# Causal masking in the attention score path: mask constants, score matmuls, row-maximum step and exponential

A Trainium2 kernel in raw Bass, reviewed for correctness before it was run.

## The reference

~~~python
import numpy as np
import jax
import jax.numpy as jnp
def _softmax(x, axis=-1):
    return jax.nn.softmax(x, axis=axis)
def _gelu(x):
    return jax.nn.gelu(x, approximate=True)
def _silu(x):
    return jax.nn.silu(x)
def _sigmoid(x):
    return jax.nn.sigmoid(x)
def _layernorm(x, axis=-1, eps=1e-05):
    m = jnp.mean(x, axis=axis, keepdims=True)
    v = jnp.var(x, axis=axis, keepdims=True)
    return (x - m) / jnp.sqrt(v + eps)
def _scatter_add(tgt, idx, src, axis=0):
    return tgt.at[idx].add(src)
def _segment_sum(src, seg, n):
    return jax.ops.segment_sum(src, seg, n)
kernel_name = 'mk_decoder_postln_d1_seqx_r4_9bbc1a'
def setup_inputs(seed: int=0):
    np.random.seed(seed)
    _w = jnp.asarray
    def _rec_inputs():
        import jax
        import jax.numpy as jnp
        _rk = jax.random.key(seed)
        x = 7.22e-05 + 1 * jax.random.normal(jax.random.fold_in(_rk, 1), (8, 256, 512), jnp.float32)
        _lenS = 256 - jax.random.randint(jax.random.fold_in(_rk, 7), (8,), 0, max(1, 256 // 4) + 1, jnp.int32)
        _lenS2 = 256 - jax.random.randint(jax.random.fold_in(_rk, 8), (8,), 0, max(1, 256 // 4) + 1, jnp.int32)
        _ctx_512P = jax.random.normal(jax.random.fold_in(_rk, 11), (8, 16, 128), jnp.float32)
        _ctx_512c = jax.random.dirichlet(jax.random.fold_in(_rk, 511), 0.3 * jnp.ones((16,), jnp.float32), (8, 256))
        _ctx_512t = jnp.einsum('bsk,bkd->bsd', _ctx_512c, _ctx_512P)
        _ctx_512t = _ctx_512t * jax.lax.rsqrt(jnp.mean(jnp.square(_ctx_512t)) + 1e-12) * 0.953939
        ctx_512 = -0.000514642 + 1.00011 * (_ctx_512t + 0.3 * jax.random.normal(jax.random.fold_in(_rk, 611), (8, 256, 128), jnp.float32))
        return (x, ctx_512)
    x, ctx_512 = _rec_inputs()
    def _L0_attn_setup():
        import math
        import jax, jax.numpy as jnp
        import numpy as np
        N_EMBD = 512
        N_HEAD = 16
        N_KV_HEAD = 4
        HEAD_DIM = N_EMBD // N_HEAD
        GROUP = N_HEAD // N_KV_HEAD
        key = jax.random.key(seed)
        ks = jax.random.split(key, 6)
        B, T = (2, 512)
        s = 1.0 / math.sqrt(N_EMBD)
        x = jax.random.normal(ks[0], (B, T, N_EMBD), dtype=jnp.float32)
        Wq = jax.random.normal(ks[1], (N_EMBD, N_HEAD * HEAD_DIM), dtype=jnp.float32) * s
        Wk = jax.random.normal(ks[2], (N_EMBD, N_KV_HEAD * HEAD_DIM), dtype=jnp.float32) * s
        Wv = jax.random.normal(ks[3], (N_EMBD, N_KV_HEAD * HEAD_DIM), dtype=jnp.float32) * s
        Wo = jax.random.normal(ks[4], (N_EMBD, N_EMBD), dtype=jnp.float32) * s
        return {'x': x, 'Wq': Wq, 'Wk': Wk, 'Wv': Wv, 'Wo': Wo}
    _L0_attn_all = _L0_attn_setup()
    _L0_attn_in = {k: v for k, v in _L0_attn_all.items() if k in ('Wq', 'Wk', 'Wv', 'Wo')}
    del _L0_attn_all
    def _L0_xattn_setup():
        import jax, jax.numpy as jnp
        import numpy as np
        B, S, H, NH, L = (2, 512, 512, 16, 128)
        HD = H // NH
        key = jax.random.key(seed)
        k1, k2, k3, k4, k5 = jax.random.split(key, 5)
        scale = 0.02
        return {'q': jax.random.normal(k1, (B, S, H), dtype=jnp.float32), 'latent_kv': jax.random.normal(k2, (B, S, L), dtype=jnp.float32), 'Wq': jax.random.normal(k3, (H, H), dtype=jnp.float32) * scale, 'Wkv_expand': jax.random.normal(k4, (2 * H, L), dtype=jnp.float32) * scale, 'Wout': jax.random.normal(k5, (H, H), dtype=jnp.float32) * scale}
    _L0_xattn_all = _L0_xattn_setup()
    _L0_xattn_in = {k: v for k, v in _L0_xattn_all.items() if k in ('Wq', 'Wkv_expand', 'Wout')}
    del _L0_xattn_all
    def _L0_ffn_setup():
        import jax, jax.numpy as jnp
        import numpy as np
        import math
        B, S, D = (2, 512, 512)
        P = 4
        PW = 2
        L = 2
        STD = 0.02
        EPS = 1e-05
        def _layer_norm(x, g, b):
            m = jnp.mean(x, axis=-1, keepdims=True)
            v = jnp.mean(jnp.square(x - m), axis=-1, keepdims=True)
            return (x - m) * jax.lax.rsqrt(v + EPS) * g + b
        key = jax.random.key(seed)
        ks = jax.random.split(key, 16)
        n = lambda k, shape: jax.random.normal(k, shape, dtype=jnp.float32) * STD
        inp = {'x': jax.random.normal(ks[0], (B, S, D), dtype=jnp.float32), 'amp_w': n(ks[1], (D, D)), 'amp_b': jnp.zeros((D,), jnp.float32), 'ph_w': n(ks[2], (D, D)), 'ph_b': jnp.zeros((D,), jnp.float32), 'ent_w': n(ks[3], (L, D, P * D)), 'ent_b': jnp.zeros((L, P * D), jnp.float32), 'ent_pw': n(ks[4], (L, P * D, D)), 'ent_pb': jnp.zeros((L, D), jnp.float32), 'path_w': n(ks[5], (L, PW, D, D)), 'path_b': jnp.zeros((L, PW, D), jnp.float32), 'phase': jax.random.normal(ks[6], (L, PW, D), dtype=jnp.float32), 'ln3_g': jnp.ones((L, D), jnp.float32), 'ln3_b': jnp.zeros((L, D), jnp.float32), 'ln4_g': jnp.ones((L, D), jnp.float32), 'ln4_b': jnp.zeros((L, D), jnp.float32)}
        return inp
    _L0_ffn_all = _L0_ffn_setup()
    _L0_ffn_in = {k: v for k, v in _L0_ffn_all.items() if k in ('amp_w', 'amp_b', 'ph_w', 'ph_b', 'ent_w', 'ent_b', 'ent_pw', 'ent_pb', 'path_w', 'path_b', 'phase', 'ln3_g', 'ln3_b', 'ln4_g', 'ln4_b')}
    del _L0_ffn_all
    return {'x': x, 'ctx_512': ctx_512, 'L0_attn_Wq': _L0_attn_in['Wq'], 'L0_attn_Wk': _L0_attn_in['Wk'], 'L0_attn_Wv': _L0_attn_in['Wv'], 'L0_attn_Wo': _L0_attn_in['Wo'], 'L0_xattn_Wq': _L0_xattn_in['Wq'], 'L0_xattn_Wkv_expand': _L0_xattn_in['Wkv_expand'], 'L0_xattn_Wout': _L0_xattn_in['Wout'], 'L0_ffn_amp_w': _L0_ffn_in['amp_w'], 'L0_ffn_amp_b': _L0_ffn_in['amp_b'], 'L0_ffn_ph_w': _L0_ffn_in['ph_w'], 'L0_ffn_ph_b': _L0_ffn_in['ph_b'], 'L0_ffn_ent_w': _L0_ffn_in['ent_w'], 'L0_ffn_ent_b': _L0_ffn_in['ent_b'], 'L0_ffn_ent_pw': _L0_ffn_in['ent_pw'], 'L0_ffn_ent_pb': _L0_ffn_in['ent_pb'], 'L0_ffn_path_w': _L0_ffn_in['path_w'], 'L0_ffn_path_b': _L0_ffn_in['path_b'], 'L0_ffn_phase': _L0_ffn_in['phase'], 'L0_ffn_ln3_g': _L0_ffn_in['ln3_g'], 'L0_ffn_ln3_b': _L0_ffn_in['ln3_b'], 'L0_ffn_ln4_g': _L0_ffn_in['ln4_g'], 'L0_ffn_ln4_b': _L0_ffn_in['ln4_b']}
def reference(x, ctx_512, L0_attn_Wq, L0_attn_Wk, L0_attn_Wv, L0_attn_Wo, L0_xattn_Wq, L0_xattn_Wkv_expand, L0_xattn_Wout, L0_ffn_amp_w, L0_ffn_amp_b, L0_ffn_ph_w, L0_ffn_ph_b, L0_ffn_ent_w, L0_ffn_ent_b, L0_ffn_ent_pw, L0_ffn_ent_pb, L0_ffn_path_w, L0_ffn_path_b, L0_ffn_phase, L0_ffn_ln3_g, L0_ffn_ln3_b, L0_ffn_ln4_g, L0_ffn_ln4_b):
    import jax
    import jax.numpy as jnp
    def _L0_attn_ref(x, Wq, Wk, Wv, Wo):
        import math
        import jax, jax.numpy as jnp
        import numpy as np
        N_EMBD = 512
        N_HEAD = 16
        N_KV_HEAD = 4
        HEAD_DIM = N_EMBD // N_HEAD
        GROUP = N_HEAD // N_KV_HEAD
        B, T, _ = x.shape
        q = (x @ Wq).reshape(B, T, N_HEAD, HEAD_DIM).transpose(0, 2, 1, 3)
        k = (x @ Wk).reshape(B, T, N_KV_HEAD, HEAD_DIM).transpose(0, 2, 1, 3)
        v = (x @ Wv).reshape(B, T, N_KV_HEAD, HEAD_DIM).transpose(0, 2, 1, 3)
        k = jnp.repeat(k, GROUP, axis=1)
        v = jnp.repeat(v, GROUP, axis=1)
        scale = 1.0 / math.sqrt(HEAD_DIM)
        att = jnp.einsum('bhqd,bhkd->bhqk', q, k) * scale
        causal = jnp.tril(jnp.ones((T, T), dtype=bool))
        att = jnp.where(causal[None, None], att, -jnp.inf)
        att = jax.nn.softmax(att, axis=-1)
        y = jnp.einsum('bhqk,bhkd->bhqd', att, v)
        y = y.transpose(0, 2, 1, 3).reshape(B, T, N_EMBD)
        return y @ Wo
    def _L0_xattn_ref(q, latent_kv, Wq, Wkv_expand, Wout):
        import jax, jax.numpy as jnp
        import numpy as np
        B, S, H, NH, L = (2, 512, 512, 16, 128)
        HD = H // NH
        b, sq, _ = q.shape
        sk = latent_kv.shape[1]
        qp = q @ Wq.T
        kv = latent_kv @ Wkv_expand.T
        k, v = jnp.split(kv, 2, axis=-1)
        qh = qp.reshape(b, sq, NH, HD).transpose(0, 2, 1, 3)
        kh = k.reshape(b, sk, NH, HD).transpose(0, 2, 1, 3)
        vh = v.reshape(b, sk, NH, HD).transpose(0, 2, 1, 3)
        inv_sqrt_d = 1.0 / jnp.sqrt(jnp.float32(HD))
        scores = jnp.einsum('bhqd,bhkd->bhqk', qh, kh) * inv_sqrt_d
        causal = jnp.tril(jnp.ones((sq, sk), dtype=bool))
        scores = jnp.where(causal, scores, jnp.finfo(scores.dtype).min)
        attn = jax.nn.softmax(scores, axis=-1)
        out = jnp.einsum('bhqk,bhkd->bhqd', attn, vh)
        out = out.transpose(0, 2, 1, 3).reshape(b, sq, H)
        return out @ Wout.T
    def _L0_ffn_ref(x, amp_w, amp_b, ph_w, ph_b, ent_w, ent_b, ent_pw, ent_pb, path_w, path_b, phase, ln3_g, ln3_b, ln4_g, ln4_b):
        import jax, jax.numpy as jnp
        import numpy as np
        import math
        B, S, D = (2, 512, 512)
        P = 4
        PW = 2
        L = 2
        STD = 0.02
        EPS = 1e-05
        def _layer_norm(x, g, b):
            m = jnp.mean(x, axis=-1, keepdims=True)
            v = jnp.mean(jnp.square(x - m), axis=-1, keepdims=True)
            return (x - m) * jax.lax.rsqrt(v + EPS) * g + b
        amp = jax.nn.sigmoid(x @ amp_w + amp_b)
        ph = jnp.tanh(x @ ph_w + ph_b) * math.pi
        h = (jnp.cos(ph) + jnp.sin(ph)) * amp
        for l in range(L):
            e = h @ ent_w[l] + ent_b[l]
            ent = e @ ent_pw[l] + ent_pb[l]
            h = _layer_norm(h + ent, ln3_g[l], ln3_b[l])
            t = jnp.einsum('bsd,pdf->pbsf', h, path_w[l]) + path_b[l][:, None, None, :]
            mod = jnp.cos(phase[l]) + jnp.sin(phase[l])
            interf = jnp.sum(t * mod[:, None, None, :], axis=0)
            h = _layer_norm(h + interf, ln4_g[l], ln4_b[l])
        return h
    x = _layernorm(x + _L0_attn_ref(x, L0_attn_Wq, L0_attn_Wk, L0_attn_Wv, L0_attn_Wo), axis=-1)
    x = _layernorm(x + _L0_xattn_ref(x, ctx_512, L0_xattn_Wq, L0_xattn_Wkv_expand, L0_xattn_Wout), axis=-1)
    x = _layernorm(x + _L0_ffn_ref(x, L0_ffn_amp_w, L0_ffn_amp_b, L0_ffn_ph_w, L0_ffn_ph_b, L0_ffn_ent_w, L0_ffn_ent_b, L0_ffn_ent_pw, L0_ffn_ent_pb, L0_ffn_path_w, L0_ffn_path_b, L0_ffn_phase, L0_ffn_ln3_g, L0_ffn_ln3_b, L0_ffn_ln4_g, L0_ffn_ln4_b), axis=-1)
    return x
_drawn_inputs = setup_inputs
def setup_inputs(seed=0):
    import zlib
    import numpy as np
    out = dict(_drawn_inputs(seed))
    spreads = {'L0_ffn_amp_b': (0.0, 0.1),
     'L0_ffn_ph_b': (0.0, 0.1),
     'L0_ffn_ent_b': (0.0, 0.1),
     'L0_ffn_ent_pb': (0.0, 0.1),
     'L0_ffn_path_b': (0.0, 0.1),
     'L0_ffn_ln3_g': (1.0, 0.2),
     'L0_ffn_ln3_b': (0.0, 0.1),
     'L0_ffn_ln4_g': (1.0, 0.2),
     'L0_ffn_ln4_b': (0.0, 0.1)}
    factors = {'L0_xattn_Wq': 21.679}
    for name, (base, spread) in spreads.items():
        noise = np.random.default_rng([zlib.crc32(name.encode()), seed]).standard_normal(out[name].shape)
        drawn = base * np.exp(spread * noise) if base else spread * noise
        out[name] = jnp.asarray(drawn.astype(out[name].dtype))
    for name, factor in factors.items():
        out[name] = (out[name] * factor).astype(out[name].dtype)
    return out
~~~

## The kernel before

This version passed the check below.

Parts that the change does not touch are left out, as marked.

~~~python
from contextlib import ExitStack
import concourse.bass as bass
from concourse import mybir
F32 = mybir.dt.float32
F32R = mybir.dt.float32r
BF16 = mybir.dt.bfloat16
ALU = mybir.AluOpType
ACT = mybir.ActivationFunctionType
AX = mybir.AxisListType
P = 128
B, S, D = 8, 256, 512
L = 128
NH, HD = 16, 32
NKV = 4
KT = D // P
TT = S // P
HG = P // HD
NG = NH // HG
EW = 4 * D
ET = EW // P
NL, NP = 2, 2
BT = 4
NB = B * S // (BT * P)
EPS = 1e-5
SCALE = HD ** -0.5
MASKED = -1e30
SQRT_HALF = 0.5 ** 0.5
PI = 3.141592653589793
N_COLS = 2 * KT + 2 * (2 * NL - 1) * KT
MOD_LINKS = 8
KV = NKV * HD
OFF_K = 0
OFF_V = OFF_K + KT * KV
OFF_Q = OFF_V + KT * KV
OFF_WO = OFF_Q + KT * D
W_ATT = OFF_WO + KT * D
OFF_CKV, OFF_CQ, OFF_COUT = 0, OFF_Q, OFF_WO
OFF_AMP, OFF_PH = 0, KT * D
OFF_ENT = [2 * KT * D, 4 * KT * D]
OFF_PATH = [3 * KT * D, 5 * KT * D]
W_FFN = 6 * KT * D
# ... lines 42 to 86 left out
def wait_alone(eng, sem, value, s_passed):
    eng.wait_ge(sem, value)
    eng.sem_inc(s_passed, 1)
def split_products(t, out, lhs, rhs, kts, first=True, last=True):
    for n, k in enumerate(kts):
        for m, (a, b) in enumerate(((0, 0), (0, 1), (1, 0))):
# ... lines 93 to 95 left out
def build(nc, A):
    with ExitStack() as whole:
        def sem(name):
            return whole.enter_context(nc.semaphore(name))
        def sb(ctx, name, shape, dt=F32):
            return ctx.enter_context(nc.sbuf_tensor(name, shape, dt))
        banks = [whole.enter_context(nc.psum_tensor(f"bank{i}", [P, 512], F32)) for i in range(8)]
# ... lines 103 to 107 left out
        with ExitStack() as ctx:
            W = sb(ctx, "w_ffn", [P, 2, W_FFN], F32R)
            bias = sb(ctx, "stage_bias", [P, 2 * NL, D])
            xT = sb(ctx, "x2T", [P, 2, KT, BT * P], F32R)
            cols = sb(ctx, "cols", [P, N_COLS])
            half_ampb = sb(ctx, "half_ampb", [P, KT])
            with ExitStack() as inner:
                fusion_phase(nc, inner, sb, sem, A, banks, W, bias, x2, xT, cols, half_ampb, ident, s_passed)
            with ExitStack() as inner:
                ffn_phase(nc, inner, sb, sem, A, banks, W, bias, x2, xT, cols, half_ampb, ident, s_passed)
class Turn:
    def __init__(self, before, own, after, base, r=None, stride=0):
        self.before, self.own, self.after = before, own, after
        self.base, self.r, self.stride = base, r, stride
        self.par = base % 2
    def lin(self, per, off=0):
        const = per * self.base + off
        return const if self.r is None else self.r * (per * self.stride) + const
    def groups(self, first, per=1, off=0):
        return self.lin(per * NG, per * (first + 1) + off)
    def steps(self):
        return NG if self.own else 2
    def scored(self, i):
        return self.own is not None
    def turned(self, i):
# ... lines 133 to 167 left out
PROLOGUE = [("sk", 0), ("sq", 0), ("sq", 1)]
SPLIT = ("sk", "sq", "ck", "cq", "x1t")
STACKED = ("sk", "sq", "ck", "cq")
P_BANKS = (3, 4)
T_BANKS, O_BANK = (5, 6), 7
class Products:
# ... lines 174 to 176 left out
    def turn(self, turns):
        rounds = 1 if turns[0].r is None else turns[0].rounds
        made, split = self.made, self.split
        for t in turns:
            t.at, t.hi_at = {}, {}
            for name in t.products():
                self.count(t.at, t.hi_at, name)
        per, per_hi = self.made - made, self.split - split
        assert rounds == 1 or per % 2 == 0
        for t in turns:
            t.per, t.per_hi = per, per_hi
        self.made, self.split = made + rounds * per, split + rounds * per_hi
    def count(self, at, hi_at, name):
        at[name] = self.made
        self.made += 1
        if name[0] in SPLIT:
            self.split += 1
            hi_at[name] = self.split
    def bank(self, t, name):
        return t.at[name] % 2
    def value(self, t, name):
        n = t.at[name] // 2 + 1
        return n if t.r is None else t.r * (t.per // 2) + n
    def tile(self, t, name, banks):
        return banks[P_BANKS[self.bank(t, name)]]
    def wait_free(self, eng, t, name):
        if t.at[name] >= 2:
            n = t.at[name] // 2
            eng.wait_ge(self.drained[self.bank(t, name)], n if t.r is None else t.r * (t.per // 2) + n)
    def wait_full(self, eng, t, name):
# ... lines 207 to 216 left out
LOADS = 3 * 16
def attention_phase(nc, ctx, sb, sem, A, banks, x2, ident, s_const, s_passed):
    W = sb(ctx, "w_att", [P, 2, W_ATT], F32R)
# ... lines 220 to 222 left out
    ctxT = sb(ctx, "ctxT", [P, 2, S], F32R)
    stage = sb(ctx, "stage", [P, HG, 2, S], F32R)
    kstage = sb(ctx, "kstage", [P, 2, 2 * S], F32R)
    K3 = 3 * HD
    q3 = sb(ctx, "q3", [P, NG, HG, S], F32R)
    k3 = sb(ctx, "k3", [P, NG // 2, HG, 2, S], F32R)
    sv = sb(ctx, "sv", [P, 2, TT, KV])
    cv = sb(ctx, "cv", [P, 2, TT, D])
    PW = S // 2 + S
    UNITS = "ABC"
    prob = sb(ctx, "prob", [P, len(UNITS), D])
    probT = sb(ctx, "probT", [P, 2, HG, PW])
    nmax = sb(ctx, "nmax", [P, 2, TT, HG])
    den = sb(ctx, "den", [P, 2, TT, HG])
    rden = sb(ctx, "rden", [P, 2, TT, HG])
    rwide = sb(ctx, "rwide", [P, 2, TT, P])
    rT = sb(ctx, "rT", [P, 2, S])
    o32 = sb(ctx, "o32", [P, 2, S])
    oT = sb(ctx, "oT", [P, 2, 2, NG, S], F32R)
    xres = sb(ctx, "xres", [P, TT, D])
    xb1 = sb(ctx, "xb1", [P, TT, D])
    stats = sb(ctx, "stats", [P, TT, 6])
    mv = sb(ctx, "mv", [P, TT, 2])
    rstd = sb(ctx, "rstd", [P, TT, 2])
    half = sb(ctx, "half", [P, 1])
    ident16 = sb(ctx, "ident16", [P, P], BF16)
    mask16 = sb(ctx, "mask16", [P, HG, P], BF16)
    W_RING = 4
    wraw = sb(ctx, "wraw", [P, W_RING, D])
    s_xT, s_ctx, s_x, s_x1 = sem("s_xT"), sem("s_ctx"), sem("s_x"), sem("s_x1")
    s_x0, s_xh, s_xs = sem("s_x0"), sem("s_xh"), sem("s_xs")
    s_ch, s_cs = sem("s_ch"), sem("s_cs")
    s_qst = [sem(f"s_qst{i}") for i in range(HG)]
    s_kst = sem("s_kst")
    s_S, s_max, s_exp, s_T = sem("s_S"), sem("s_max"), sem("s_exp"), sem("s_T")
    s_cpA, s_cpB = sem("s_cpA"), sem("s_cpB")
    s_rden, s_wide = sem("s_rden"), sem("s_wide_r")
    s_O, s_rT, s_o = sem("s_O"), sem("s_rT"), sem("s_o")
    s_oh, s_os = sem("s_oh"), sem("s_os")
    s_bn, s_agg = sem("s_bn"), sem("s_agg")
    s_var, s_rstd, s_norm = sem("s_var"), sem("s_rstd"), sem("s_norm")
    pr = Products([sem("s1_full0"), sem("s1_full1")], [sem("s1_drained0"), sem("s1_drained1")], sem("s1_hi"))
    pro = Turn(None, None, "self", -1)
    pro.at, pro.hi_at = {}, {}
    for name in PROLOGUE:
        pr.count(pro.at, pro.hi_at, name)
    first = Turn(None, "self", "self", 0)
    selfs = [Turn("self", "self", "self", 1), Turn("self", "self", "self", 2)]
# ... lines 271 to 275 left out
    ROUNDS = (B - 2) // 2
    for ts in ([first], selfs, [last_self], [first_cross], crosses, [last_cross], [flush]):
        for t in ts:
            if len(ts) == 2:
                t.r, t.rounds, t.stride = 0, ROUNDS, 2
        pr.turn(ts)
# ... lines 282 to 295 left out
    U = len(UNITS)
    x2f = x2[:, :, :].rearrange("p t d -> p (t d)")
    raw_at, raw = 0, {}
    for n, width in (("w_k", KT * KV), ("w_q", KT * D), ("w_v", KT * KV), ("w_o", KT * D)):
        raw[n] = x2f[:, raw_at:raw_at + width]
        raw_at += width
    s_wraw = {n: sem(f"s_raw_{n}") for n in raw}
    s_wring = [sem(f"s_wring{i}") for i in range(W_RING)]
    s_whi, s_wlo = sem("s_whi"), sem("s_wlo")
    SELF_PIECES = [(n, off + c, raw[n][:, c:c + D]) for n, off in (("w_k", OFF_K), ("w_q", OFF_Q), ("w_v", OFF_V), ("w_o", OFF_WO))
                   for c in range(0, raw[n].shape[1], D)]
    CROSS_PIECES = [("w_ckv", 0, OFF_CKV)] + [("w_cq", c, OFF_CQ + c * D) for c in range(KT)] + [("w_ckv", 1, OFF_CKV + D)] + \
                   [("w_cout", c, OFF_COUT + c * D) for c in range(KT)]
    KEYS, QUERIES, VALUES, OUTPUTS = 1, 1 + KT, 2 + KT, 2 + 2 * KT
    C_KEYS, C_QUERIES, C_VALUES, C_OUTPUTS = OUTPUTS + 1, OUTPUTS + 1 + KT, OUTPUTS + 2 + KT, OUTPUTS + 2 + 2 * KT
    def split_at(t, i, early):
        if t is first and i < 2 and not early:
            return VALUES + 2 * i, VALUES + 2 * i + 2
        if t is last_self:
            return {(0, False): (OUTPUTS, C_KEYS), (1, False): (C_KEYS, C_KEYS + 2), (2, True): (C_KEYS + 2, C_QUERIES),
                    (3, False): (C_QUERIES, C_VALUES)}.get((i, early), (0, 0))
        if t is first_cross and i >= 2 and not early:
            return C_VALUES + 2 * (i - 2), C_VALUES + 2 * (i - 1)
        return 0, 0
    with nc.Block() as block:
        @block.sync
        def _(q):
# ... lines 323 to 338 left out
            def stack_q(t, name, n):
                kind, i = name
                pr.wait_drained(q, t, name)
                q.sem_inc(s_passed, 1)
                if n.base > 0:
                    wait_alone(q, s_S, n.lin(U * NG, U * (i + 1 - NG)), s_passed)
                for row, part in enumerate((0, 1, 0)):
                    q.dma_start(q3[row:K3:3, i, :, :].bitcast(F32), stage[:, i, part, :].bitcast(F32)).then_inc(s_qst[i], 16)
            def stack_k(t, name, n):
                kind, i = name
                pr.wait_drained(q, t, name)
                q.sem_inc(s_passed, 1)
                if kind == "sk" and n.base > 1:
                    wait_alone(q, s_S, n.lin(U * NG, -U * NG), s_passed)
                if kind == "ck":
                    wait_alone(q, s_S, n.lin(U * NG, U * (2 * i + 2 - NG)), s_passed)
                for row, part in enumerate((0, 0, 1)):
                    rows = slice(row, K3, 3)
                    if kind == "sk":
                        q.dma_start(k3[rows, n.par, :, 1, :].bitcast(F32), kstage[:, part, 0:S].bitcast(F32)).then_inc(s_kst, 16)
                    else:
                        q.dma_start(k3[rows, i, :, :, :].rearrange("p j g s -> p j (g s)").bitcast(F32), kstage[:, part, :].bitcast(F32)).then_inc(s_kst, 16)
            def next_turn(t):
                return Turn(None, None, None, t.base + 1, t.r, t.stride)
            def stack(t, name):
                n = t if name[0] in ("sq", "cq") and name[1] >= 2 else next_turn(t)
# ... lines 365 to 373 left out
            def body(t):
# ... lines 375 to 383 left out
                if t.own == "cross" and t.after == "cross":
                    wait_alone(q, s_cs, t.lin(1, 1 - B), s_passed)
                    q.dma_start(ctx_raw[:, :], ctx_of[t.lin(1, 1 - B)]).then_inc(s_ctx, 16)
                for i in range(t.steps()):
                    for name in t.fillers(i):
                        stack(t, name)
                    if t is last_self and i < 3:
                        for n in range(W_RING + (0, 1, 3)[i], W_RING + (1, 3, 5)[i]):
                            load_piece(n)
                    if t is first_cross and i == 0:
                        load_piece(len(CROSS_PIECES) - 1)
                if t.before == "self" and t.own == "self":
                    wait_alone(q, s_norm, t.lin(TT), s_passed)
                    q.dma_start(xres[:, :, :], x_of[t.lin(1)]).then_inc(s_x, 16)
            every_turn(q, body)
        @block.gpsimd
        def _(g):
            g.memset(ident[:, :], 0.0).then_inc(s_const, 1)
            g.memset(ident16[:, :], 0.0).then_inc(s_const, 1)
            g.memset(mask16[:, :, :], 0.0).then_inc(s_const, 1)
            g.memset(half[:, :], -0.5).then_inc(s_const, 1)
            g.wait_ge(s_const, 4)
            for m in (ident, ident16):
                g.affine_select(out=m[:, :], in_=m[:, :], compare_op=ALU.not_equal, fill=1.0, base=0,
                                pattern=[[-1, P]], channel_multiplier=1).then_inc(s_const, 1)
            g.affine_select(out=mask16[:, :, :], in_=mask16[:, :, :], compare_op=ALU.is_ge, fill=MASKED, base=0,
                            pattern=[[0, HG], [-1, P]], channel_multiplier=1).then_inc(s_const, 1)
            def split(hi, lo, raw, s_h, s_l, n):
                g.tensor_scalar(hi, raw, 1.0, 1.0, ALU.mult, ALU.mult).then_inc(s_h, 1)
                g.wait_ge(s_h, n)
                g.tensor_tensor(lo, raw, hi.bitcast(F32), ALU.subtract).then_inc(s_l, 1)
            def body(t):
                def copies(i):
                    n = t.groups(i)
                    wait_alone(g, s_rden, n, s_passed)
                    src = rden[:, i % 2, :, :].rearrange("p t (j o) -> p t j o", o=1).broadcast_to([P, TT, HG, HD])
                    g.tensor_scalar(rwide[:, i % 2, :, :].rearrange("p t (j d) -> p t j d", j=HG), src, 1.0, 1.0, ALU.mult, ALU.mult).then_inc(s_wide, 1)
                def split_output(i):
                    n = t.groups(i)
                    wait_alone(g, s_o, n, s_passed)
                    par = t.par if i >= 0 else 1 - t.par
                    split(oT[:, par, 0, i % NG, :], oT[:, par, 1, i % NG, :], o32[:, i % 2, :], s_oh, s_os, n)
                def split_x():
                    wait_alone(g, s_xT, t.lin(16, 32), s_passed)
                    split(xT[:, 1 - t.par, 0, :, :], xT[:, 1 - t.par, 1, :, :], xT_raw[:, :, :], s_xh, s_xs, t.lin(1, 1))
# ... lines 429 to 434 left out
                def rstd_of(name):
                    n = t.lin(TT, name[1] + 1 - TT)
                    wait_alone(g, s_agg, n, s_passed)
                    i = name[1]
                    g.tensor_scalar(rstd[:, i, 0:1], mv[:, i, 1:2], EPS, None, ALU.add).then_inc(s_var, 1)
                    g.wait_ge(s_var, n)
                    g.tensor_tensor(rstd[:, i, 1:2], rstd[:, i, 0:1], half[:, :], ALU.pow).then_inc(s_rstd, 1)
# ... lines 442 to 455 left out
        def _(s):
# ... lines 457 to 466 left out
            def hi(t, name, out, scale=1.0):
                pr.wait_full(s, t, name)
                src = pr.tile(t, name, banks)[:, 0:512 if len(out.shape) == 3 else out.shape[1]]
                if len(out.shape) == 3:
                    src = src.rearrange("p (k s) -> p k s", k=KT)
                s.activation(out, src, ACT.Copy, scale=scale).then_inc(pr.s_hi, 1)
            def values(t, name, out):
                pr.wait_full(s, t, name)
                pr.drain(t, name, s.activation(out, pr.tile(t, name, banks)[:, 0:out.shape[1]], ACT.Copy))
            def projection(t, name):
                kind, i = name
                if kind in ("sq", "cq"):
                    uses = t.lin(LOADS, LOADS if i < 2 else 0)
                    if t.base > 0 or (i < 2 and t.base == 0):
                        s.wait_ge(s_qst[i], uses)
                    hi(t, name, stage[:, i, 0, :], SCALE)
                elif kind == "sk":
                    if t.base >= 0:
                        s.wait_ge(s_kst, t.lin(LOADS, LOADS))
                    hi(t, name, kstage[:, 0, 0:S])
# ... lines 487 to 499 left out
                projection(pro, name)
            weights(QUERIES, VALUES)
            def body(t):
                def step(i):
                    if t.turned(i):
                        s.wait_ge(s_T, t.groups(i - 2, U, 1))
                        bank = banks[T_BANKS[(U * (i - 1)) % 2]]
                        s.activation(probT[:, (i - 1) % 2, :, 0:P], bank[:, :].rearrange("p (j q) -> p j q", j=HG), ACT.Copy).then_inc(s_cpA, 1)
                    if not t.scored(i):
                        return
                    for u in range(U):
                        if u and t.turned(i):
                            s.wait_ge(s_T, t.groups(i - 2, U, u + 1))
                        s.wait_ge(s_max, t.groups(i - 1, U, u + 1))
                        heads = range(HG) if u == 0 else range(2 * (u - 1), 2 * u)
                        width, qt = (P, 0) if u == 0 else (S, 1)
                        for c, j in enumerate(heads):
                            ins = s.activation(prob[:, u, c * width:(c + 1) * width], banks[u][:, c * width:(c + 1) * width], ACT.Exp,
                                               bias=nmax[:, i % 2, qt, j:j + 1], accum_out=den[:, i % 2, qt, j:j + 1])
                        ins.then_inc(s_exp, 1)
                for i in range(t.steps()):
                    step(i)
                    weights(*split_at(t, i, True))
                    for name in t.fillers(i):
                        projection(t, name)
                    if t is first_cross and i == 2:
                        pr.wait_full(s, t, ("wo", TT - 1))
                    weights(*split_at(t, i, False))
            every_turn(s, body)
        @block.vector
        def _(v):
            def weights(first, last):
                for n in range(first, last):
                    if n < OUTPUTS:
                        _, off, src = SELF_PIECES[n]
                    else:
                        off, src = CROSS_PIECES[n - OUTPUTS][2], wraw[:, (n - OUTPUTS) % W_RING, :]
                    v.wait_ge(s_whi, n + 1)
                    v.tensor_tensor(W[:, 1, off:off + D], src, W[:, 0, off:off + D].bitcast(F32), ALU.subtract).then_inc(s_wlo, 1)
            def lo(t, name, hi, out, scale=1.0):
                pr.wait_hi(v, t, name)
                src = pr.tile(t, name, banks)[:, 0:512 if len(out.shape) == 3 else out.shape[1]]
                if len(out.shape) == 3:
                    src = src.rearrange("p (k s) -> p k s", k=KT)
                pr.drain(t, name, v.scalar_tensor_tensor(out, src, scale, hi.bitcast(F32), ALU.mult, ALU.subtract))
            def projection(t, name):
                kind, i = name
                if kind in ("sq", "cq"):
                    lo(t, name, stage[:, i, 0, :], stage[:, i, 1, :], SCALE)
                elif kind == "sk":
                    lo(t, name, kstage[:, 0, 0:S], kstage[:, 1, 0:S])
                elif kind == "ck":
                    lo(t, name, kstage[:, 0, :], kstage[:, 1, :])
                elif kind == "x1t":
                    x1T = xT[:, 1 - t.par, :, :, i * P:(i + 1) * P]
                    lo(t, name, x1T[:, 0, :, :], x1T[:, 1, :, :])
            v.wait_ge(s_x0, 1)
            v.tensor_tensor(xT[:, 0, 1, :, :], xT_raw[:, :, :], xT[:, 0, 0, :, :].bitcast(F32), ALU.subtract).then_inc(s_xs, 1)
            weights(0, QUERIES)
            for name in PROLOGUE:
                projection(pro, name)
            weights(QUERIES, VALUES)
            def body(t):
                def maxima(i, u):
                    v.wait_ge(s_S, t.groups(i - 1, U, u + 1))
                    width, qt = (P, 0) if u == 0 else (S, 1)
                    heads = slice(0, HG) if u == 0 else slice(2 * (u - 1), 2 * u)
                    v.tensor_reduce(nmax[:, i % 2, qt, heads], banks[u][:, :].rearrange("p (j k) -> p j k", k=width), AX.X, ALU.max, negate=True).then_inc(s_max, 1)
                def probT_tile(i, u):
                    v.wait_ge(s_T, t.groups(i - 1, U, u + 1))
                    bank = banks[T_BANKS[(U * i + u) % 2]]
                    v.tensor_copy(probT[:, i % 2, 2 * (u - 1):2 * u, P:PW], bank[:, :].rearrange("p (j q) -> p j q", j=2)).then_inc(s_cpB, 1)
                def reciprocals(i):
                    v.wait_ge(s_exp, t.groups(i, U))
                    v.reciprocal(rden[:, i % 2, :, :], den[:, i % 2, :, :]).then_inc(s_rden, 1)
                def output(i):
                    n = t.groups(i)
                    v.wait_ge(s_O, n)
                    bank = banks[O_BANK]
                    v.tensor_copy(rT[:, i % 2, :], bank[:, S:2 * S]).then_inc(s_rT, 1)
                    v.wait_ge(s_rT, n)
                    if t.before or i >= 2:
                        v.wait_ge(s_os, t.groups(i - 2))
                    v.tensor_tensor(o32[:, i % 2, :], bank[:, 0:S], rT[:, i % 2, :], ALU.mult).then_inc(s_o, 1)
                def step(i):
                    if t.scored(i):
                        for u in range(U):
                            maxima(i, u)
# ... lines 588 to 594 left out
                def add_and_measure(name):
# ... lines 596 to 601 left out
                    ins = v.tensor_tensor(xres[:, i, :], pr.tile(t, name, banks)[:, :], xres[:, i, :] if kind == "wo" else out, ALU.add)
# ... lines 603 to 611 left out
                for i in range(t.steps()):
                    step(i)
                    weights(*split_at(t, i, True))
                    ready = None
                    for name in t.fillers(i):
# ... lines 617 to 622 left out
                    if ready:
                        normalise(*ready)
                    weights(*split_at(t, i, False))
            every_turn(v, body)
            v.wait_ge(s_norm, B * 2 * TT)
        @block.tensor
        def _(t_):
            def feature_major(t, name, w, src, kts, at=0):
                pr.wait_free(t_, t, name)
                pr.filled(t, name, split_products(t_, pr.tile(t, name, banks)[:, 0:S], w, src, kts))
            def token_major(t, name, src, w, kts, width):
                pr.wait_free(t_, t, name)
                pr.filled(t, name, split_products(t_, pr.tile(t, name, banks)[:, 0:width], src, w, kts))
            def weight(off, h, row, first_, n):
                return W[:, h, off + row * D + first_:off + row * D + first_ + n]
            def project_out(t, name, off):
# ... lines 639 to 643 left out
                pr.filled(t, name, split_products(t_, pr.tile(t, name, banks)[:, :], lambda h, c: oT[:, par, h, c, i * P:(i + 1) * P],
                                                  lambda h, c: weight(off, h, c, 0, D), range(KT)))
            def projection(t, name):
                kind, i = name
                tok, own, nxt = slice(i * P, (i + 1) * P), t.par, 1 - t.par
                if kind == "sk":
                    t_.wait_ge(s_xs, t.lin(1, 2))
# ... lines 651 to 659 left out
                elif kind == "ck":
# ... lines 661 to 663 left out
                    for g in (0, 1):
                        ins = split_products(t_, pr.tile(t, name, banks)[:, g * S:(g + 1) * S], lambda h, c: weight(OFF_CKV, h, 0, (2 * i + g) * P, P),
                                             lambda h, c: ctxT[:, h, :], [0], first=g == 0)
                    pr.filled(t, name, ins)
                elif kind == "cv":
                    token_major(t, name, lambda h, c: ctxT[:, h, tok], lambda h, c: weight(OFF_CKV, h, 1, 0, D), [0], D)
                elif kind == "wo":
                    project_out(t, name, OFF_WO)
                elif kind == "wout":
                    project_out(t, name, OFF_COUT)
                elif kind == "x1t":
                    if i == 0:
                        t_.wait_ge(s_x1, t.lin(16, 32 - 16 * B))
                    pr.wait_free(t_, t, name)
                    for c in range(KT):
                        ins = t_.transpose(pr.tile(t, name, banks)[:, c * P:(c + 1) * P], xb1[:, i, c * P:(c + 1) * P], ident[:, :])
                    pr.filled(t, name, ins)
            t_.wait_ge(s_xs, 1)
            for name in PROLOGUE:
                t_.wait_ge(s_wlo, KEYS if name[0] == "sk" else QUERIES)
                projection(pro, name)
            t_.wait_ge(s_wlo, VALUES)
            t_.wait_ge(s_const, 7)
            def body(t):
                def scores(i):
                    t_.wait_ge(s_qst[i], t.lin(LOADS, LOADS))
                    if t.own == "self":
                        g = 2 * t.par + 1
                        if i == 0:
                            t_.wait_ge(s_kst, t.lin(LOADS, LOADS))
                    else:
                        g = i
                        if i % 2 == 0:
                            t_.wait_ge(s_kst, t.lin(2 * LOADS, LOADS * (B + i // 2 + 1) - 2 * LOADS * B))
                    kh, qh = k3[0:K3, g // 2, :, g % 2, :], q3[0:K3, i, :, :]
                    for u in range(U):
                        bank = banks[u]
                        if t.turned(i):
                            t_.wait_ge(s_exp, t.groups(i - 2, U, u + 1))
                        if u == 0:
                            t_.matmul(bank[:, :].rearrange("p (j k) -> p j k", j=HG), ident16[:, :], mask16[:, :, :], start=True, stop=False, skip_group_check=True)
                            for j in range(HG):
                                ins = t_.matmul(bank[:, j * P:(j + 1) * P], qh[:, j, 0:P], kh[:, j, 0:P], start=False, stop=j == HG - 1, skip_group_check=True)
                        else:
                            diag = bank[:, :].rearrange("p (j c k) -> p j c k", j=2, c=2)[:, :, 1, :]
                            t_.matmul(diag, ident16[:, :], mask16[:, 0:2, :], start=True, stop=False, skip_group_check=True)
                            for c in (0, 1):
                                j = 2 * (u - 1) + c
                                ins = t_.matmul(bank[:, c * S:(c + 1) * S], qh[:, j, P:S], kh[:, j, :], start=False, stop=c == 1, skip_group_check=True)
                        ins.then_inc(s_S, 1)
                def transposes(i, u):
                    t_.wait_ge(s_exp, t.groups(i - 1, U, u + 1))
                    if u == 2:
                        t_.wait_ge(s_cpA, t.groups(i))
                    elif t.before or i > 0:
                        t_.wait_ge(s_cpB, t.groups(i - 1, 2, u - 1))
                    bank = banks[T_BANKS[(U * i + u) % 2]]
                    for c in range(HG):
                        ins = t_.transpose(bank[:, c * P:(c + 1) * P], prob[:, u, c * P:(c + 1) * P], ident[:, :])
                    ins.then_inc(s_T, 1)
                def outputs(i):
                    n = t.groups(i)
                    bank = banks[O_BANK]
                    g = i % NG
                    own = t.group_kind(i)
                    par = t.par if i >= 0 else 1 - t.par
                    t_.wait_ge(s_cpA, n)
                    t_.wait_ge(s_cpB, t.groups(i, 2))
                    if t.before or i > 0:
                        t_.wait_ge(s_o, t.groups(i - 1))
                    if i == 0:
                        for u in range(TT):
                            pr.wait_drained(t_, t, ("sv" if own == "self" else "cv", u))
                    for kt in range(2):
                        for j in range(HG):
                            v_ = cv[:, par, kt, HD * (HG * g + j):HD * (HG * g + j + 1)] if own == "cross" else sv[:, par, kt, HD * j:HD * (j + 1)]
                            t_.matmul(bank[HD * j:HD * (j + 1), kt * P:S], v_, probT[:, i % 2, j, kt * S:S + kt * P],
                                      start=kt == 0, stop=kt == 1, skip_group_check=True)
                    t_.wait_ge(s_wide, n)
                    for qt in range(TT):
                        ins = t_.transpose(bank[:, S + qt * P:S + (qt + 1) * P], rwide[:, i % 2, qt, :], ident[:, :])
                    ins.then_inc(s_O, 1)
                for i in range(t.steps()):
                    if t.scored(i):
                        scores(i)
                    if t.turned(i):
# ... lines 750 to 764 left out
def fusion_phase(nc, ctx, sb, sem, A, banks, W, bias, x2, xT, cols, half_ampb, ident, s_passed):
    R, HR = 4, 2
# ... lines 767 to 773 left out
    NM = NP * KT
    mod = sb(ctx, "mod", [P, NL * NM])
    turns = sb(ctx, "turns", [P, NL * NM])
    diag = t32[:, :, :].rearrange("p z (c j) -> p (z c) j", j=P)
    pbias = sb(ctx, "pbias", [P, NP, D])
    ebias = sb(ctx, "ebias", [P, D])
# ... lines 780 to 797 left out
    MOD_BANKS = (KT + 1, KT + 2)
    layers = W[:, :, 2 * KT * D:].rearrange("p h (l z c) -> p h l z c", l=NL, z=2)
    gates = W[:, :, 0:2 * KT * D].rearrange("p h (l c) -> p h l c", l=2)
    SUM_LINKS = 3 + 3 * KT
    AUX = 2 * KT
    FIN = 3 * KT
    AHEAD = {s_lo.name: R, s_prod.name: R, s_tile.name: 1, s_acc.name: 1, s_t32.name: 1}
    ahead = lambda s_: AHEAD[s_.name]
    def own(k):
        return slice(k * P, (k + 1) * P)
    with nc.Block() as block:
        @block.sync
# ... lines 810 to 843 left out
        def _(g):
# ... lines 845 to 850 left out
            with g.Fori(0, NL) as l:
                for kt in range(ET):
# ... lines 853 to 861 left out
                    if kt >= 1:
                        g.tensor_tensor(acc[:, :], acc[:, :], prod[:, :], ALU.add).then_inc(s_acc, 1)
        @block.scalar
        def _(s):
# ... lines 866 to 871 left out
            with s.Fori(0, NL) as l:
# ... lines 873 to 878 left out
                for kt in range(ET):
# ... lines 880 to 882 left out
                    else:
                        s.wait_ge(s_tile, l * (ET - 1) + (max(kt - HR + 1, 0) + ahead(s_tile)))
                    s.activation(tile[:, kt % HR, 0, :, :], raw[:, kt % R, :, :], ACT.Copy).then_inc(s_hi, 1)
                    if kt in (1, 3, 5, 7):
# ... lines 887 to 895 left out
        def _(v):
# ... lines 897 to 901 left out
            for i in range(BT):
# ... lines 903 to 905 left out
                if i == 0:
                    M = 1.5 * 2 ** 23
# ... lines 908 to 919 left out
            with v.Fori(0, NL) as l:
                def spread():
                    col = mod[:, :].rearrange("p (l c o) -> p l c o", l=NL, o=1)[:, l, :, :].broadcast_to([P, NM, P])
                    v.wait_ge(s_wlo, l * (2 * KT) + 1)
                    one = ident[:, :].rearrange("p (o j) -> p o j", o=1).broadcast_to([P, NM, P])
                    v.tensor_tensor(diag[:, :, :], one, col, ALU.mult).then_inc(s_diag, 1)
                def path_bias():
                    v.wait_ge(s_small, l * 32 + 32)
# ... lines 928 to 935 left out
                def path(k):
# ... lines 937 to 942 left out
                    if k >= 2:
                        v.wait_ge(s_wlo, l * (2 * KT) + (KT + k - 1))
                    v.tensor_tensor(t32[:, k % 2, :], a[:, 0, :], a[:, 1, :], ALU.add).then_inc(s_t32, 1)
                def gate_lo(n):
                    v.wait_ge(s_whi, l * FIN + (n + 1))
# ... lines 948 to 966 left out
                v.wait_ge(full[KT], l + 2)
                v.tensor_tensor(bias[:, 2 * l, :], banks[KT][:, :], ebias[:, :], ALU.add).then_inc(drained[KT], 1)
                assert links[s_sum.name] == SUM_LINKS, links
        @block.tensor
        def _(t):
# ... lines 972 to 975 left out
            with t.Fori(0, NL) as l:
# ... lines 977 to 997 left out
                t.wait_ge(drained[KT], l + 1)
                t.matmul(banks[KT][:, :], ones[:, :], acc[:, :], start=True, stop=True).then_inc(full[KT], 1)
            t.wait_ge(s_t32, NL * KT + ahead(s_t32))
            t.wait_ge(s_wlo, NL * 2 * KT)
            for name, m, bank in EARLY:
                gate_products(t, banks[bank], W, xT, name, m)
EARLY = [("ph", 0, 6), ("amp", 0, 7)]
# ... lines 1005 to 1008 left out
def ffn_order(last):
    UN = 2 * NL * BT
# ... lines 1011 to 1019 left out
def ffn_phase(nc, ctx, sb, sem, A, banks, W, bias, x2, xT, cols, half_ampb, ident, s_passed):
    BS = BT * P
    UN = 2 * NL * BT
# ... lines 1023 to 1027 left out
    HT = 4
# ... lines 1029 to 1052 left out
    LN = UN + BT
    NORMS = list(range(UN - 1)) + [UN, UN - 1] + [UN + i for i in range(1, BT)]
# ... lines 1055 to 1076 left out
    with nc.Block() as block:
# ... lines 1078 to 1098 left out
        def _(g):
# ... lines 1100 to 1106 left out
            def body(b, plan, last):
                def rstd_of(u):
                    i = u % BT
                    m = b * LN + number[u]
                    wait_alone(g, s_agg, m, s_passed)
                    g.tensor_scalar(rstd[:, i, 0:1], mv[:, i, 1:2], EPS, None, ALU.add).then_inc(s_var, 1)
                    g.wait_ge(s_var, m)
                    g.tensor_tensor(rstd[:, i, 1:2], rstd[:, i, 0:1], nhalf[:, :], ALU.pow).then_inc(s_rstd, 1)
# ... lines 1115 to 1119 left out
                def residual(i):
                    x = x2[:, b * BT + i, :]
                    g.tensor_tensor(x, x, lnb[:, :], ALU.add).then_inc(s_res, 1)
                def last_gain(i):
                    g.wait_ge(s_norm, b * UN + (UN - BT + i + 1))
# ... lines 1125 to 1143 left out
        def _(s):
# ... lines 1145 to 1149 left out
            def gates(k, block):
                for m in range(KT):
# ... lines 1152 to 1156 left out
                    k.wait_drained(("ph", m))
                    s.activation(wave[:, m % 2, :], wave[:, m % 2, :], ACT.Abs, bias=angles[:, 1:2]).then_inc(s_u, 1)
                    s.wait_ge(s_u, n)
                    s.activation(wave[:, m % 2, :], wave[:, m % 2, :], ACT.Sin, bias=angles[:, 0:1], scale=-PI).then_inc(s_sin, 1)
                    k.wait_full(("amp", m))
                    k.drain(("amp", m), s.activation(amp[:, m % 2, :], banks[k.plan.bank(("amp", m))][:, :], ACT.Tanh, bias=half_ampb[:, m:m + 1], scale=0.5))
                    s.wait_ge(s_h0, n)
                    s.activation(hT[:, 0, m, :], wave[:, m % 2, :], ACT.Copy, scale=SQRT_HALF).then_inc(s_h0hi, 1)
            gates(Banks(s, plan_pro, 0), 0)
            def body(b, plan, last):
# ... lines 1167 to 1188 left out
        def _(v):
# ... lines 1190 to 1193 left out
            def h0(k, block, m):
                n = block * KT + (m + 1)
                k.wait_drained(("amp", m))
                v.wait_ge(s_sin, n)
                v.scalar_tensor_tensor(wave[:, m % 2, :], amp[:, m % 2, :], 1.0, wave[:, m % 2, :], ALU.add, ALU.mult).then_inc(s_h0, 1)
                v.wait_ge(s_h0hi, n)
                v.scalar_tensor_tensor(hT[:, 1, m, :], wave[:, m % 2, :], SQRT_HALF, hT[:, 0, m, :].bitcast(F32), ALU.mult, ALU.subtract).then_inc(s_h0lo, 1)
# ... lines 1201 to 1203 left out
            def body(b, plan, last):
# ... lines 1205 to 1224 left out
                def finish(i):
                    n = b * BT + (i + 1)
                    v.wait_ge(s_g, n)
                    v.wait_ge(s_res, n)
                    v.tensor_tensor(y[:, i, :], y[:, i, :], x2[:, b * BT + i, :], ALU.add).then_inc(s_sum, 1)
                    v.wait_ge(s_sum, n)
                    statistics(UN + i)
# ... lines 1232 to 1346 left out
def kernel(**inputs):
# ... lines 1348 to 1351 left out
    A = {n: nc.dram_tensor(f"in_{n}", v.shape, mybir.dt.from_np(v.dtype), kind="ExternalInput").ap() for n, v in arrays.items()}
    A["out"] = nc.dram_tensor("out", (B, S, D), F32, kind="ExternalOutput").ap()
# ... lines 1354 to 1357 left out
~~~

## The change

The causal mask is taken off the tensor engine. Each bank of scores used to begin with a bf16 identity-times-mask matmul; now it holds only the score products. The vector engine then makes one fused pass per head that adds a float32 mask, negates the scores in place in PSUM and reduces them with `min`. That yields the negative row maximum, and the scalar engine's `Exp` undoes the sign with `scale=-1.0`.

~~~diff
--- before.py
+++ after.py
@@ -244,10 +244,9 @@
     stats = sb(ctx, "stats", [P, TT, 6])
     mv = sb(ctx, "mv", [P, TT, 2])
     rstd = sb(ctx, "rstd", [P, TT, 2])
     half = sb(ctx, "half", [P, 1])
-    ident16 = sb(ctx, "ident16", [P, P], BF16)
-    mask16 = sb(ctx, "mask16", [P, HG, P], BF16)
+    mask = sb(ctx, "mask", [P, S])
     W_RING = 4
     wraw = sb(ctx, "wraw", [P, W_RING, D])
     s_xT, s_ctx, s_x, s_x1 = sem("s_xT"), sem("s_ctx"), sem("s_x"), sem("s_x1")
     s_x0, s_xh, s_xs = sem("s_x0"), sem("s_xh"), sem("s_xs")
@@ -398,17 +397,15 @@
             every_turn(q, body)
         @block.gpsimd
         def _(g):
             g.memset(ident[:, :], 0.0).then_inc(s_const, 1)
-            g.memset(ident16[:, :], 0.0).then_inc(s_const, 1)
-            g.memset(mask16[:, :, :], 0.0).then_inc(s_const, 1)
+            g.memset(mask[:, :], 0.0).then_inc(s_const, 1)
             g.memset(half[:, :], -0.5).then_inc(s_const, 1)
-            g.wait_ge(s_const, 4)
-            for m in (ident, ident16):
-                g.affine_select(out=m[:, :], in_=m[:, :], compare_op=ALU.not_equal, fill=1.0, base=0,
-                                pattern=[[-1, P]], channel_multiplier=1).then_inc(s_const, 1)
-            g.affine_select(out=mask16[:, :, :], in_=mask16[:, :, :], compare_op=ALU.is_ge, fill=MASKED, base=0,
-                            pattern=[[0, HG], [-1, P]], channel_multiplier=1).then_inc(s_const, 1)
+            g.wait_ge(s_const, 3)
+            g.affine_select(out=ident[:, :], in_=ident[:, :], compare_op=ALU.not_equal, fill=1.0, base=0,
+                            pattern=[[-1, P]], channel_multiplier=1).then_inc(s_const, 1)
+            g.affine_select(out=mask[:, P:S], in_=mask[:, P:S], compare_op=ALU.is_ge, fill=MASKED, base=0,
+                            pattern=[[-1, P]], channel_multiplier=1).then_inc(s_const, 1)
             def split(hi, lo, raw, s_h, s_l, n):
                 g.tensor_scalar(hi, raw, 1.0, 1.0, ALU.mult, ALU.mult).then_inc(s_h, 1)
                 g.wait_ge(s_h, n)
                 g.tensor_tensor(lo, raw, hi.bitcast(F32), ALU.subtract).then_inc(s_l, 1)
@@ -514,9 +511,9 @@
                         heads = range(HG) if u == 0 else range(2 * (u - 1), 2 * u)
                         width, qt = (P, 0) if u == 0 else (S, 1)
                         for c, j in enumerate(heads):
                             ins = s.activation(prob[:, u, c * width:(c + 1) * width], banks[u][:, c * width:(c + 1) * width], ACT.Exp,
-                                               bias=nmax[:, i % 2, qt, j:j + 1], accum_out=den[:, i % 2, qt, j:j + 1])
+                                               scale=-1.0, bias=nmax[:, i % 2, qt, j:j + 1], accum_out=den[:, i % 2, qt, j:j + 1])
                         ins.then_inc(s_exp, 1)
                 for i in range(t.steps()):
                     step(i)
                     weights(*split_at(t, i, True))
@@ -560,12 +557,15 @@
                 projection(pro, name)
             weights(QUERIES, VALUES)
             def body(t):
                 def maxima(i, u):
-                    v.wait_ge(s_S, t.groups(i - 1, U, u + 1))
+                    wait_alone(v, s_S, t.groups(i - 1, U, u + 1), s_passed)
                     width, qt = (P, 0) if u == 0 else (S, 1)
-                    heads = slice(0, HG) if u == 0 else slice(2 * (u - 1), 2 * u)
-                    v.tensor_reduce(nmax[:, i % 2, qt, heads], banks[u][:, :].rearrange("p (j k) -> p j k", k=width), AX.X, ALU.max, negate=True).then_inc(s_max, 1)
+                    for c, j in enumerate(range(HG) if u == 0 else range(2 * (u - 1), 2 * u)):
+                        scored = banks[u][:, c * width:(c + 1) * width]
+                        ins = v.tensor_tensor_reduce(scored, scored, mask[:, S - width:S], scale=-1.0, scalar=3e38, op0=ALU.add, op1=ALU.min,
+                                                     accum_out=nmax[:, i % 2, qt, j:j + 1])
+                    ins.then_inc(s_max, 1)
                 def probT_tile(i, u):
                     v.wait_ge(s_T, t.groups(i - 1, U, u + 1))
                     bank = banks[T_BANKS[(U * i + u) % 2]]
                     v.tensor_copy(probT[:, i % 2, 2 * (u - 1):2 * u, P:PW], bank[:, :].rearrange("p (j q) -> p j q", j=2)).then_inc(s_cpB, 1)
@@ -682,9 +682,9 @@
             for name in PROLOGUE:
                 t_.wait_ge(s_wlo, KEYS if name[0] == "sk" else QUERIES)
                 projection(pro, name)
             t_.wait_ge(s_wlo, VALUES)
-            t_.wait_ge(s_const, 7)
+            t_.wait_ge(s_const, 5)
             def body(t):
                 def scores(i):
                     t_.wait_ge(s_qst[i], t.lin(LOADS, LOADS))
                     if t.own == "self":
@@ -699,18 +699,12 @@
                     for u in range(U):
                         bank = banks[u]
                         if t.turned(i):
                             t_.wait_ge(s_exp, t.groups(i - 2, U, u + 1))
-                        if u == 0:
-                            t_.matmul(bank[:, :].rearrange("p (j k) -> p j k", j=HG), ident16[:, :], mask16[:, :, :], start=True, stop=False, skip_group_check=True)
-                            for j in range(HG):
-                                ins = t_.matmul(bank[:, j * P:(j + 1) * P], qh[:, j, 0:P], kh[:, j, 0:P], start=False, stop=j == HG - 1, skip_group_check=True)
-                        else:
-                            diag = bank[:, :].rearrange("p (j c k) -> p j c k", j=2, c=2)[:, :, 1, :]
-                            t_.matmul(diag, ident16[:, :], mask16[:, 0:2, :], start=True, stop=False, skip_group_check=True)
-                            for c in (0, 1):
-                                j = 2 * (u - 1) + c
-                                ins = t_.matmul(bank[:, c * S:(c + 1) * S], qh[:, j, P:S], kh[:, j, :], start=False, stop=c == 1, skip_group_check=True)
+                        width, at = (P, 0) if u == 0 else (S, P)
+                        heads = list(range(HG) if u == 0 else range(2 * (u - 1), 2 * u))
+                        for c, j in enumerate(heads):
+                            ins = t_.matmul(bank[:, c * width:(c + 1) * width], qh[:, j, at:at + P], kh[:, j, 0:width], start=c == 0, stop=c == len(heads) - 1, skip_group_check=True)
                         ins.then_inc(s_S, 1)
                 def transposes(i, u):
                     t_.wait_ge(s_exp, t.groups(i - 1, U, u + 1))
                     if u == 2:
~~~

## The check

The check is the build for the chip, then a run in the instruction-level simulator with its race detector on. The run must end, and the outputs must be finite and agree with the reference within bounds. The ways it can end:

A. it passes
B. a data race: two accesses to the same memory (SBUF, PSUM or DRAM) that nothing orders, a PSUM bank conflict among them
C. a semaphore race: a wait that different increments can meet, or an increment or clear that is not ordered with a wait and can change what the wait sees
D. deadlock or hang: instructions wait on each other for ever, whether the build finds the cycle, the simulator stops, or the run times out
E. NaN or inf turns up in an output or on the way
F. wrong values: finite, but they differ from the reference by more than the check allows
G. a read of memory that was never written or still holds another tile's data, or an access out of bounds
H. the build refuses the kernel: no space, an operand or instruction that the hardware rules do not allow, or a check of the builder such as low-precision accumulation
I. the chip stops the program with an error

## The review, before the run

**Sign and numerics (least trusted place).** `v.tensor_tensor_reduce(scored, scored, mask[...], scale=-1.0, scalar=3e38, op0=ALU.add, op1=ALU.min, ...)` is right only if `scale` multiplies the result of `op0`.
- In that reading the output is `-(s + mask)`. A masked element becomes about +1e30 and cannot win the `min`. The accumulator is `-max(s + mask)`.
- `Exp` then sees `-1 * (-(s + mask)) - max`, which is the usual softmax argument. Masked terms give exp(-1e30) = 0.
- If `scale` multiplied `in0` first, a masked element would be `-s - 1e30` and would win the `min`. Any row with a masked key would then be wrong.
- `MASKED = -1e30` and `min` from a start of 3e38 fit together only in the first reading, and the argument names suit it. No line shown proves it.

No infinity arises: 3e38 is below the float32 maximum, and every row keeps its diagonal key.

**Mask layout.** `affine_select` on `mask[:, P:S]` keeps 0 where p - k >= 0 and fills elsewhere. Columns 0 to 127 stay zero from the memset.
- Unit 0 has width 128 and reads `mask[:, 128:256]`, the triangle for query tile 0.
- Units 1 and 2 have width 256 and read `mask[:, 0:256]`: all visible, then the triangle for query tile 1.

Both match the old mask.

**Accumulation bits.** `start=c == 0` clears the written bits of the whole bank. Later heads find clear bits in their own columns and overwrite, one of the idioms the Trainium skill's PSUM page gives. The old units 1 and 2 already relied on it: the start matmul covered only `diag`, and the other columns were written with `start=False`. The `ck` product does the same with `first=g == 0`. The in-place vector write leaves the bits alone, and the next group starts with a fresh clear.

**s_const.** Three memsets, then `g.wait_ge(s_const, 3)`, then two selects, total 5. The tensor engine waits for 5. The phases that follow are not handed `s_const`.

**Read of `mask` on the vector engine.** There is no direct wait, but the chain is complete: select, `s_const` 5, tensor engine, score matmul, `s_S`, vector wait. Reuse of `nmax` is already covered by such a chain through the tensor engine.

**Banks 0 to 2.**
- The tensor engine writes, and the last matmul increments `s_S`.
- The vector engine waits on that, rewrites the bank, and its last instruction increments `s_max`.
- The scalar engine waits for `s_max`, and its last `Exp` increments `s_exp`.
- The tensor engine waits for `s_exp` before it writes the bank again.

No two engines hold one bank together.

**Counts.** There is still one `s_S`, one `s_max` and one `s_exp` per unit, 12 each per scored turn. All existing `t.groups(..., U, u + 1)` values stay right, including in the register-counted turns.

**Increment on the last instruction only.** Four or two vector instructions now share one `s_max` increment. They write disjoint columns and complete in order; the exponentials already do the same on the scalar engine. No instruction reads an earlier one's result.

**`nmax` parity.** Group i writes slot `i % 2` after `s_S` for group i. The matmul behind that had waited for `s_exp` of group i-1, so readers from group i-2 are done.

**`s_passed`.** The vector engine adds plain increments through `wait_alone`. Nothing shown waits on this semaphore, and several engines already increment it.

**Operand rules.** One PSUM input, one SBUF input, float32 output to PSUM, accumulator to SBUF as [128, 1]. The Trainium skill's PSUM page forbids two PSUM tensor inputs in one vector instruction and narrow vector writes; neither occurs. In-place operation has identical input and output patterns.

**Space.** 256 + 1024 bytes per partition are replaced by 1024.

**Remaining doubt.** The builder or back end might refuse this fused instruction with `add` and `min`. The switch to `wait_alone` before it suggests that its limits on carried waits were considered.

Chances: A 77%, B 3%, C 1%, D 1%, E 1%, F 7%, G 1%, H 8%, I 1%.

Forecast: A

## The result

The version passed the check. It also gave the right result on a Trainium2 chip.

## Which parts matter

Each of these was run through the same check:

- the change without its part at lines 564 to 567 (from `v.wait_ge(s_S, t.groups(i - 1, U, u + 1))`) of the kernel before: gave wrong values ("output 0 (8, 256, 512): relative error 2.883e-01 (under 2e-2 is asked for); farthest at (2, 8, 340): -1.9372241497039795 for 2.275351047515869")

## Why

The old bank of scores held `s + mask`. The reduce took `-max`, and `Exp` added it as a bias. The new bank holds plain `s` until the vector engine rewrites it. Mask, sign and row maximum now depend on one instruction.

**Sign and scale order.** The instruction has `scale=-1.0`, `op0=ALU.add`, `op1=ALU.min`.
- If the scale acts on the sum, the bank becomes `-(s + mask)`. A masked element is about +1e30 and loses the `min`, and `nmax` is `-max(s + mask)`. `Exp` with `scale=-1.0` then computes `exp(s + mask - max)`.
- If the scale acted on the scores alone, a masked element would be about -1e30 and would win. `Exp` would give 1 at masked keys and 0 at visible ones in every row that has a masked key.

The second reading would give wrong values in almost every row. The pass in the simulator and the right result on the chip rule it out.

**The run with a part left out.** With the old `v.tensor_reduce(..., ALU.max, negate=True)` put back and the rest kept, nothing applied the mask, and `Exp` computed `exp(-s - max)`. The outputs were wrong, with a relative error of 2.883e-01. The other edits therefore need the vector pass. That run removes mask and sign together, so it does not show how much each contributes.

**Mask columns.** `mask[:, S - width:S]` is columns 128 to 255 for unit 0, the triangle. For units 1 and 2 it is all 256 columns: zeros, then the triangle. Using `mask[:, 0:width]` would have left query tile 0 without a mask (not run).

**Bank reuse.** The tensor engine's last product raises `s_S`. The vector engine waits with `wait_alone(v, s_S, t.groups(i - 1, U, u + 1), s_passed)`. Its last instruction raises `s_max`, the last `Exp` raises `s_exp`, and the tensor engine waits for that before it writes the bank again. The vector engine's new write to PSUM falls inside an order that already covered its read.

**Written bits.** Vector writes do not clear them, so the next group meets set bits over negated scores. `start=c == 0` clears the bank, and each head then overwrites its own columns. With `start=False` on every head, new scores would be added to old `-(s + mask)` (not run).

**Counts.** `s_const` gets three memsets and two selects, 5 in all. The wait changed from 7 to 5; left at 7 it could not be met (not run). `s_max` still rises once per unit, 3 per group and 12 per scored turn. Had `then_inc` been on each head's instruction, a group would have raised it by 8 and the scalar engine's waits would have passed early (not run).

**Reading `mask` and reusing `nmax`.** The vector engine has no direct wait on the mask. The order runs from the select through `s_const` 5, the tensor engine and the score products to `s_S`. The race detector accepted it. Group i writes slot `i % 2` of `nmax` only after products that waited for the exponentials of group i-1, so the readers of group i-2 are done.

**Not settled.** No run shows whether `wait_alone` is needed in front of the fused instruction. The run with the part left out used the plain `v.wait_ge`, but with the old instruction. Speed was not shown.

## On a chip

The check's race detector looks for PSUM bank conflicts, but a simulator pass is no proof for silicon: the Trainium skill's page "PSUM — Partial Sum Buffer" says the hardware does not arbitrate such accesses, and this change adds a vector write to banks 0 to 2. In the code the `s_S`, `s_max` and `s_exp` chain keeps the engines apart, and the version gave the right result on a Trainium2 chip.

## The review in hindsight

The review was right. The step that decided it was the sign reading, "right only if `scale` multiplies the result of `op0`". It worked out both readings and saw that the masked element would win the `min` in the wrong one. It noted that `MASKED = -1e30` and the 3e38 start fit only the right one, and said openly that no line proves it. The runs confirmed that reading.

The bank order, the `s_const` total of 5 and the unchanged `s_max` count were also closed with lines and numbers, and all held.

One step was thin. It said that the vector instructions "complete in order", so that one increment on the last covers all heads, and supported this only by the scalar engine's existing habit. The outcome agrees with it.

## What to carry to other kernels

When a mask or a sign moves from one engine to another, write out the value of a masked and of a visible element after every step, under each possible order of scale and operation, and see which one wins the reduction. Check every consumer of the rewritten buffer: in the run above, restoring the old reduce while keeping the other edits gave wrong values. When a vector write is added to a PSUM bank, check that the next matmul group clears the written bits, because vector writes leave them as they were. Recount each setup semaphore when constants are removed.
